# A change to a kernel

A Trainium2 kernel in raw Bass. Each change is traced through the code before it is run; then its result is given, and at the end why.

## The inputs

From the reference program:

~~~python
kernel_name = 'mk_gnn_resnorm_d2_gnn_r8_c187a4'
~~~

The reference program's inputs, by name, type and shape:

~~~text
x: float32 [12500, 64]
src: int32 [200000]
dst: int32 [200000]
edge_attr_16: float32 [200000, 16]
L0_gnn_W1: float32 [144, 64]
L0_gnn_b1: float32 [64]
L0_gnn_W2: float32 [144, 64]
L0_gnn_b2: float32 [64]
L0_gnn_W3: float32 [144, 64]
L0_gnn_b3: float32 [64]
L1_gnn_W1: float32 [64, 64]
L1_gnn_b1: float32 [64]
L1_gnn_W2: float32 [64, 64]
L1_gnn_b2: float32 [64]
~~~

## The kernel

This version passes the check below. Parts that the changes do not touch are left out, as marked.

~~~python
import itertools
from contextlib import ExitStack
import concourse.bass as bass
from concourse import mybir
F32 = mybir.dt.float32
BF16 = mybir.dt.bfloat16
FP8 = mybir.dt.float8e4
FP16 = mybir.dt.float16
U8 = mybir.dt.uint8
I32 = mybir.dt.int32
ALU = mybir.AluOpType
ACT = mybir.ActivationFunctionType
# ... lines 13 to 15 left out
def bass_gnn_resnorm(nc, x, src, dst, edge_attr, W, b, out):
    N, D = x.shape
    E, ED = edge_attr.shape
    P = 128
    TILES = 8
    GROUP = TILES * P
    GROUPS = -(-E // GROUP)
    GROUPS += GROUPS % 2
    WINDOW = 128
    WINDOWS = -(-N // WINDOW)
# ... lines 26 to 29 left out
    BATCH = TURN * TURNS
    BATCHES = -(-N // BATCH)
    NODES = max(BATCHES * BATCH, N - 1 + WINDOW, WINDOWS * WINDOW)
# ... lines 33 to 38 left out
    DENSE = 20
    SCATTERED = (DENSE * BATCH * E // N - GROUP) // (2 * GROUP) * 2
    LOOSE = GROUPS - SCATTERED
    BLOCKS = -(-N // P)
    CHUNKS = 7
    CHUNK = BLOCKS // CHUNKS
# ... lines 45 to 48 left out
    assert BLOCKS == CHUNK * CHUNKS and BLOCKS * P == BATCHES * BATCH and BATCHES == 4 * CHUNKS
# ... lines 50 to 57 left out
    SPAN = 4
    BINS = BATCH // SPAN
    PER_WINDOW = 16
    WIDTH = SPAN * PER_WINDOW
    COLUMNS = BLOCKS * SPAN
    PIECE = BLOCKS * WIDTH
    RING = 6
    BUILT = DENSE * CHUNKS
    assert CHUNKS * WIDTH == BATCH and COLUMNS <= 512
    POSITIONS = DENSE * CHUNKS
# ... lines 68 to 85 left out
    for plan in (first_plan, later_plan):
        plan.group_of = {q: i for i, q in enumerate(plan.group_at)}
        assert len(plan.group_of) == LOOSE
        plan.opens = {d: min(q for q, at in enumerate(plan.chunk_at) if at and at[0] == d) for d in range(DENSE)}
        plan.closes = {d: max(q for q, at in enumerate(plan.chunk_at) if at and at[0] == d) for d in range(DENSE)}
        plan.number = [sum(1 for at in plan.chunk_at[:q] if at) for q in range(plan.span)]
    UNITS = []
    for t in range(first_plan.span):
        if t < SCATTERED:
            UNITS.append((t, t, None))
        if t in first_plan.group_of:
            UNITS.append((t, SCATTERED + first_plan.group_of[t], first_plan.group_of[t]))
    assert sorted(g for _, g, _ in UNITS) == list(range(GROUPS))
    UNIT_OF_GROUP = {g: u for u, (_, g, _) in enumerate(UNITS)}
    EDGE_UNIT_AT = {t: u for u, (t, _, i) in enumerate(UNITS) if i is None}
    LOOSE_UNIT_AT = {t: u for u, (t, _, i) in enumerate(UNITS) if i is not None}
    ADDS_AFTER = list(itertools.accumulate(1 if i is None else 3 for _, _, i in UNITS))
    def units_needed(batch):
        return [UNIT_OF_GROUP[g] for g in range(SCATTERED if batch >= DENSE else 0, need_abs(batch))]
    def first_adds(batch):
        return ADDS_AFTER[max(units_needed(batch))]
    first_plan.start, later_plan.start = {}, {}
    ready = {}
    for batch in range(BATCHES):
        sums = max(UNITS[u][0] for u in units_needed(batch)) + 1
        ready[batch] = max(sums, first_plan.closes[batch] + 1) if batch < DENSE else sums
    at = 0
    for batch in sorted(range(BATCHES), key=lambda batch: ready[batch]):
        at = max(ready[batch], at + 4)
        first_plan.start[batch] = at
    for batch in range(BATCHES):
        later_plan.start[batch] = later_plan.closes[batch] + 1 if batch < DENSE else 0
        if groups_needed(batch):
            later_plan.start[batch] = max(later_plan.start[batch],
                                          later_plan.group_at[groups_needed(batch) - 1] + 1)
    for plan in (first_plan, later_plan):
        plan.order = sorted(range(BATCHES), key=lambda batch: plan.start[batch])
# ... lines 123 to 136 stand in the diff
        def pb(name):
            return ctx.enter_context(nc.psum_tensor(name, [P, 512], F32))
        def sem(name):
            return ctx.enter_context(nc.semaphore(name))
        table_x = nc.dram_tensor("table_x", (BATCHES * BATCH, ROW), BF16).ap()
        table_a = nc.dram_tensor("table_a", (BATCHES * BATCH, ROW), BF16).ap()
        table_b = nc.dram_tensor("table_b", (BATCHES * BATCH, ROW), BF16).ap()
        matrix = nc.dram_tensor("matrix", (DENSE * P, CHUNKS * PIECE), U8).ap()
        key_dram = nc.dram_tensor("key_dram", (SCATTERED * GROUP + P,), F32)
        cut_dram = nc.dram_tensor("cut_dram", (UPPER * P,), I32).ap()
        least_dram = nc.dram_tensor("least_dram", (1, GROUPS), F32).ap()
        wide_dram = nc.dram_tensor("wide_dram", (1, GROUPS), F32).ap()
        broken_dram = nc.dram_tensor("broken_dram", (1, P), F32).ap()
        tables = [table_x, table_a, table_b, table_a, table_b]
        key_flat = key_dram.ap()
        key_rows = key_flat.rearrange("(e o) -> e o", o=1)
# ... lines 153 to 160 left out
        cut_index = sb("cut_index", [BINS, DENSE], I32)
# ... lines 162 to 165 left out
        onehot = sb("onehot", [P, 2, TILES, WINDOW], BF16)
        count_16 = sb("count_16", [P, WINDOW], BF16)
        iota_x = sb("iota_x", [P, COLUMNS], FP16)
        ident = sb("ident", [P, P])
# ... lines 170 to 181 left out
        assert CHUNK * D == 2 * BATCH
# ... lines 183 to 186 left out
        far_onehot = work[:, 0, :, :].rearrange("p k c -> p (k c)")[:, 0:TILES * WINDOW // 2].bitcast(BF16)
        far_onehot = far_onehot.rearrange("p (j w) -> p j w", j=TILES)
        count_i = onehot[:, :, :, :].rearrange("p k j w -> p (k j w)").bitcast(I32)[:, 0:COLUMNS]
# ... lines 190 to 193 left out
        ring_words = RING * (P + COLUMNS) // 2
        ring = build[:, 0:ring_words].bitcast(BF16).rearrange("p (r c) -> p r c", r=RING)
        outside, x_i, lane_i, bin_i, lane_f0, lane_f1, x_f0, x_f1 = (
            build[:, ring_words + n * BINS:ring_words + (n + 1) * BINS] for n in range(8))
        key_i = outside.bitcast(I32)
        x_i, lane_i, bin_i = (of.bitcast(I32) for of in (x_i, lane_i, bin_i))
        lane_f, x_f = (lane_f0, lane_f1), (x_f0, x_f1)
        key_tile = build[0:BINS, ring_words + 8 * BINS:ring_words + 8 * BINS + P]
        assert ring_words + 8 * BINS + P <= 6 * BATCH
# ... lines 203 to 206 left out
        by_group, at = of_words(sums_own, 0, pairs, 2 * GROUP)
        by_group_f, at = of_words(sums_own, at, pairs, 2 * GROUP)
        hot_low, at = of_words(sums_own, 0, P, hot_words)
        at = max(at, 4 * GROUP)
        dst_i, at = of_words(sums_own, at, P, GROUPS * TILES)
        dst_f, at = of_words(sums_own, at, P, GROUPS * TILES)
        line_f, at = of_words(sums_own, at, P, LINE + HALO)
        key_f, at = of_words(sums_own, at, P, LINE + NEAR_HALO)
        step_f, at = of_words(sums_own, at, P, LINE + HALO)
        hot_high, at = of_words(sums_own, at, P, SAMPLES * UPPER // 2 + 1)
        low_f, at = of_words(sums_own, at, P, SAMPLES)
        high_f, at = of_words(sums_own, at, P, SAMPLES)
        high_i, at = of_words(sums_own, at, P, SAMPLES)
        hist, at = of_words(sums_own, at, P, UPPER)
        prefix_a, at = of_words(sums_own, at, P, UPPER)
        prefix_b, at = of_words(sums_own, at, P, UPPER)
        cuts, at = of_words(sums_own, at, P, UPPER)
        cuts_i, at = of_words(sums_own, at, P, UPPER)
        verdict, at = of_words(sums_own, at, P, 12)
        bounds, at = of_words(sums_own, at, pairs, 6)
        below, at = of_words(sums_own, at, P, P)
        ones, at = of_words(sums_own, at, P, P)
        pad, at = of_words(sums_own, at, 1, P)
        assert at <= NODES
        by_group, dst_i, cuts_i, high_i = (of.bitcast(I32) for of in (by_group, dst_i, cuts_i, high_i))
# ... lines 232 to 235 left out
        line_dst, at = of_words(spare, 0, P, LINE + HALO)
        line_src, at = of_words(spare, at, P, LINE + NEAR_HALO)
        bin_line, at = of_words(spare, at, P, LINE + NEAR_HALO)
        lane_line, at = of_words(spare, at, P, LINE + NEAR_HALO)
        near_32, at = of_words(spare, at, P, GROUPS * TILES)
        least_all, at = of_words(spare, at, P, GROUPS)
        assert at <= SLOTS * PIECE // 4
        line_dst, line_src, bin_line, lane_line = (of.bitcast(I32) for of in (line_dst, line_src, bin_line, lane_line))
        near_32 = near_32.rearrange("p (g j) -> p g j", j=TILES)
        count_far, at = of_words(spare, 0, P, WINDOW)
        far, at = of_words(spare, at, P, 2 * TILES)
        far = far.rearrange("p (k j) -> p k j", k=2)
        wide_row, at = of_words(spare, at, 1, GROUPS)
        wide_row = wide_row.bitcast(I32)
        index, at = of_words(spare, at, P, 2 * TILES)
# ... lines 251 to 255 left out
        low_bank = [pb(n) for n in ("window", "side", "conv", "dense_sum")]
        pair_bank = [ctx.enter_context(nc.psum_tensor(f"pair{k}", [P, 2, 512], F32)) for k in range(2)]
        window = [low_bank[0], pair_bank[0][:, 0, :]]
        side = [low_bank[1], pair_bank[0][:, 1, :]]
        conv = [low_bank[2], pair_bank[1][:, 0, :]]
        dense_sum = [low_bank[3], pair_bank[1][:, 1, :]]
        x_banks = low_bank
        names = ("dst_in group_in line_in weights_in const const_i cleared prep least_out least_in "
                 "near_ready onehot_ready summed added group_done edge_spread edge_rest edge_split "
# ... lines 265 to 271 left out
                 "key_landed key_turned decode_step decoded bin_hot bin_done evicted").split()
        S = {n: sem(n) for n in names}
# ... lines 274 to 281 left out
        def before(layer, layers=range(LAYERS)):
            return BATCHES * sum(1 for other in layers if other < layer)
        def reach(eng, s, value):
            if not (isinstance(value, int) and value <= 0):
                eng.wait_ge(s, value)
# ... lines 287 to 294 left out
        class Way:
# ... lines 296 to 301 left out
            def adds(self, layer):
                if self.uneven:
                    return GROUPS + 2 * layer * self.many
                return ADDS_AFTER[-1] + 2 * (layer - 1) * self.many
# ... lines 306 to 315 left out
        UNEVEN, EVEN = Way(True), Way(False)
# ... lines 317 to 324 left out
        def steps_at(stages, plan, q):
            for n, batch in enumerate(plan.order):
                if q - plan.start[batch] in stages:
                    stages[q - plan.start[batch]](n, n % 2, nodes_of(batch))
        def all_pairs(eng, group, start, stop):
            def pair_of(pair):
                for k in range(2):
                    group(pair * 2 + k, k)
# ... lines 333 to 335 left out
        LOAD_SLOT = [j % 2 if j < POSITIONS else j % SLOTS for j in range(LAYERS * POSITIONS)]
        LOAD_AFTER, LOAD_COUNT = [], []
        for j, slot in enumerate(LOAD_SLOT):
            earlier = [i for i in range(max(0, j - 2 * SLOTS), j) if LOAD_SLOT[i] == slot]
            LOAD_AFTER.append(earlier[-1] if earlier else None)
            LOAD_COUNT.append(sum(1 for i in range(j + 1) if LOAD_SLOT[i] == slot))
        def stores_of(layer, batches):
            place = {batch: n for n, batch in enumerate(PLANS[layer].order)}
# ... lines 344 to 349 left out
        def table_chunk(table, c):
            return table[c * CHUNK * P:(c + 1) * CHUNK * P, :].rearrange("(b l) d -> l b d", l=P)
        block = ctx.enter_context(nc.Block())
        @block.sync
        def _(sp):
# ... lines 355 to 384 left out
            for layer in range(LAYERS):
                for half in range(2):
                    c = slice(half * D, (half + 1) * D)
                    if layer < GCN1:
# ... lines 389 to 391 left out
                        for part in range(PARTS):
                            loads.append((edge_w[PART_AT[part]:PART_AT[part] + ED, layer, c],
# ... lines 394 to 398 left out
                    for to, of in loads:
                        sp.dma_start(to, of).then_inc(S["weights_in"], 16)
# ... lines 401 to 408 left out
            sp.dma_start(cut_index[:, :], cut_dram[0:DENSE * BINS].rearrange("(d p) -> p d", p=BINS),
# ... lines 410 to 420 left out
            def both_attributes(pair):
                for k in range(2):
                    attributes(pair * 2 + k, pair * 2 + k, k)
            def sources(layer, g, k):
# ... lines 425 to 427 left out
                of = src[bass.ds(g * GROUP, held * TILES)]
                sp.dma_start(index[0:held, k, :], of.rearrange("(p j) -> p j", j=TILES)).then_inc(fetched[k], 16)
# ... lines 430 to 446 left out
            def counts_load(j):
                layer, number = divmod(j, POSITIONS)
                batch, c = [at for at in PLANS[layer].chunk_at if at][number]
                slot = LOAD_SLOT[j]
# ... lines 451 to 455 left out
                elif LOAD_AFTER[j] is None:
                    for k in range(2):
                        sp.wait_ge(window_stored[k], 16 * len(range(k, BUILT, 2)))
                rows = matrix[batch * P:(batch + 1) * P, :].rearrange("l (v s) -> l v s", v=CHUNKS)
                sp.dma_start(counts[:, slot, :].bitcast(U8).rearrange("p (v s) -> p v s", v=CHUNKS),
                             rows[:, :, c * CHUNK * WIDTH:(c + 1) * CHUNK * WIDTH]).then_inc(counts_landed[slot], 16)
            def window_store(w):
                batch, v = divmod(w, CHUNKS)
                sp.wait_ge(S["evicted"], PER_WINDOW // 2 * (w + 1))
                sp.dma_start(matrix[batch * P:(batch + 1) * P, v * PIECE:(v + 1) * PIECE],
                             counts[:, 2 + w % 2, :].bitcast(U8)).then_inc(window_stored[w % 2], 16)
            def parts_load(layer, c):
                for k, value in enumerate(stores_of(layer - 1, batches_of(c))):
                    reach(sp, stored[k], value)
                sp.dma_start(parts[:, c * CHUNK:(c + 1) * CHUNK, :], table_chunk(tables[layer], c)
                             ).then_inc(parts_landed[c], 16)
            def stores_at(layer, q):
                plan = PLANS[layer]
                for n, batch in enumerate(plan.order):
                    if q - plan.start[batch] == STORE_STEP[layer]:
                        store_of(layer)(n, n % 2, nodes_of(batch), batch == BATCHES - 1)
            def first_attributes(t):
                for of, at in ((LOOSE_UNIT_AT, t + 1), (EDGE_UNIT_AT, t + 2)):
                    if at in of:
                        u = of[at]
                        attributes(u, UNITS[u][1], u % 2)
            sp.wait_ge(S["uneven_ready"], 1)
            is_uneven = sp.value_load(uneven[0:1, 0:1], min_val=0, max_val=1)
            with sp.If(is_uneven > 0):
# ... lines 485 to 487 left out
                for layer in range(LAYERS):
                    for g in range(2):
                        sources(layer, g, g)
                    rounds(sp, lambda pair: [sources(layer, pair * 2 + k, k) for k in range(2)], 1, GROUPS // 2 - 1)
# ... lines 492 to 499 left out
            with sp.If(is_uneven < 1):
# ... lines 501 to 503 left out
                for layer in range(LAYERS):
                    plan = PLANS[layer]
                    for q in range(plan.span):
# ... lines 507 to 509 left out
                        if layer == 0:
                            first_attributes(q)
                            if q < BUILT:
                                window_store(q)
                        at = q + (2 if layer == 0 else SLOTS)
                        until = layer * POSITIONS + (plan.number[at] + 1 if at < plan.span else
# ... lines 516 to 522 left out
                        if layer < LAYERS - 1 and c in EARLY:
                            sp.wait_ge(S["counts_used"], layer * POSITIONS + plan.number[q] + 1)
# ... lines 525 to 531 left out
        def _(pool):
# ... lines 533 to 538 left out
            pool.iota(count_i[:, 0:COLUMNS], pattern=[[1, COLUMNS]], base=0, channel_multiplier=0).then_inc(S["const_i"], 1)
# ... lines 540 to 545 left out
            def gather_keys(d):
                reach(pool, S["key_turned"], d)
                pool.indirect_dma_start(
                    out=key_tile[:, :], out_offset=None, in_=key_rows,
# ... lines 550 to 568 left out
            with pool.If(is_uneven < 1):
# ... lines 570 to 577 left out
                def gather_tile(i, j):
                    if i > 1 and j == 0:
                        pool.wait_ge(S["summed"], LOOSE_UNIT_AT[first_plan.group_at[i - 2]] + 1)
# ... lines 581 to 587 left out
                for t in range(-1, first_plan.span):
                    for of, at in ((LOOSE_UNIT_AT, t), (EDGE_UNIT_AT, t + 1)):
                        if at in of:
                            split_edges(of[at])
                    if t >= 0 and t + CHUNKS in TURN_AT:
                        gather_keys(TURN_AT[t + CHUNKS])
# ... lines 594 to 605 left out
        def _(act):
            def spread_edges(spent):
                def spread(u, k):
                    landings = u // 2 if isinstance(u, int) else (u - k) // 2
                    reach(act, edge_landed[k], landings * 16 + 16)
                    reach(act, spent, u - 1)
                    act.copy(edge_f[:, k, :, 0:ED], edge_in[:, k, :].rearrange("p (j d) -> p j d", d=ED)
                             ).then_inc(S["edge_spread"], 1)
                return spread
# ... lines 615 to 682 left out
            def load_x(c):
                first, last = c * CHUNK * P, min((c + 1) * CHUNK * P, N)
# ... lines 685 to 693 left out
            for c in range(CHUNKS):
                blocks = slice(c * CHUNK, (c + 1) * CHUNK)
                act.wait_ge(x_landed[c % 4], x_loads(c))
                act.copy(parts[:, blocks, 0:D], table_in[c % 4]).then_inc(S["x_high"], 1)
                for q in range(4):
                    first, last = c * CHUNK + q * 4, min(c * CHUNK + q * 4 + 4, (c + 1) * CHUNK)
# ... lines 700 to 706 left out
                if c + 4 < CHUNKS:
                    load_x(c + 4)
            act.wait_ge(S["keys_stored"], 16)
            act.wait_ge(S["cuts_in"], 16)
            act.wait_ge(S["uneven_ready"], 1)
            act.copy(sums_own[:, :], zeros[:, :].to_broadcast((P, NODES))).then_inc(S["zeroed"], 1)
            act.wait_ge(S["const"], CONSTANTS)
            act.wait_ge(S["weights_in"], 16 * WEIGHT_LOADS)
            is_uneven = act.value_load(uneven[0:1, 0:1], min_val=0, max_val=1)
            with act.If(is_uneven > 0):
                all_pairs(act, spread_edges(S["group_done"]), 0, GROUPS // 2)
                for layer in range(LAYERS):
                    step_of = whole_phase(stages(UNEVEN, layer))
                    step_of(0)
                    rounds(act, step_of, 1, HALF)
            with act.If(is_uneven < 1):
# ... lines 723 to 735 stand in the diff
                    for k, value in enumerate(stores_of(layer - 1, batches_of(c))):
                        reach(act, stored[k], value)
                    act.dma_start(parts[:, c * CHUNK:(c + 1) * CHUNK, :], table_chunk(tables[layer], c)
                                  ).then_inc(parts_landed[c], 16)
                spread(0, 0)
                for t in range(first_plan.span):
                    steps_at(stages(EVEN, 0), first_plan, t)
# ... lines 743 to 757 stand in the diff
                    for q in range(POSITIONS):
                        if q < trail(layer - 1):
                            steps_at(stages(EVEN, layer - 1), last, last.span + q)
                            for c in LATE:
                                finished = max(last.start[n] for n in batches_of(c)) + STORE_STEP[layer - 1] + 1
                                if q == max(finished - last.span, 0):
                                    late_parts(layer, c)
                        steps_at(stages(EVEN, layer), later_plan, q)
                for q in range(trail(LAYERS - 1)):
                    steps_at(stages(EVEN, LAYERS - 1), later_plan, POSITIONS + q)
        @block.vector
        def _(dve):
            dve.memset(by_group[96:pairs, :], -1).then_inc(S["cleared"], 1)
            dve.memset(line_src[96:P, LINE:LINE + NEAR_HALO], NOWHERE).then_inc(S["cleared"], 1)
            dve.memset(dst_i[:, FULL * TILES:GROUPS * TILES], -1).then_inc(S["cleared"], 1)
            dve.memset(index_all[:, LOOSE - 1, :], 0).then_inc(S["cleared"], 1)
# ... lines 774 to 780 left out
            dve.tensor_scalar(ident[:, :], count_i[:, 0:P], 0.0, None, ALU.is_equal).then_inc(S["const"], 1)
            dve.tensor_scalar(below[:, :], count_i[:, 0:P], 0.0, None, ALU.is_gt).then_inc(S["const"], 1)
            dve.wait_ge(S["const"], 3)
            dve.tensor_scalar(center.rearrange("p (h j) -> p h j", h=2),
                              ident[D:2 * D, D:2 * D].unsqueeze(1).to_broadcast((D, 2, D)),
# ... lines 786 to 789 left out
            dve.tensor_copy(iota_x[:, :], count_i[:, 0:COLUMNS]).then_inc(S["const"], 1)
# ... lines 791 to 795 left out
            pair = "p (k e) -> p k e"
# ... lines 797 to 799 left out
            dve.tensor_reduce(bounds[:, 2:4], by_group_f.rearrange(pair, k=2), AX.X, ALU.max).then_inc(S["prep"], 1)
# ... lines 801 to 805 left out
            dve.tensor_reduce(bounds[:, 0:2], held.rearrange(pair, k=2), AX.X, ALU.min).then_inc(S["prep"], 1)
# ... lines 807 to 809 left out
            dve.tensor_scalar(bounds[:, 4:6], bounds[:, 2:4], float(WINDOW), None, ALU.is_ge).then_inc(S["prep"], 1)
# ... lines 811 to 831 left out
            then(dve.tensor_scalar(line_dst, line_dst, SPAN - 1, None, ALU.bitwise_and))
            then(dve.scalar_tensor_tensor(out=key_f, in0=line_src, scalar=float(SPAN), in1=line_dst[:, near_own],
# ... lines 834 to 840 left out
            dve.tensor_copy(hist, pair_bank[0][:, 0, 0:UPPER]).then_inc(S["hist_held"], 1)
            dve.wait_ge(S["prefix_ready"], 1)
            then(dve.memset(prefix_a[:, 0:1], 0.0))
            then(dve.tensor_copy(prefix_a[:, 1:UPPER], pair_bank[1][:, 0, 0:UPPER - 1]))
            of, to = prefix_a, prefix_b
            shift_by = 1
            while shift_by < UPPER:
                then(dve.tensor_copy(to[:, 0:shift_by], of[:, 0:shift_by]))
                then(dve.tensor_tensor(to[:, shift_by:UPPER], of[:, shift_by:UPPER], of[:, 0:UPPER - shift_by], ALU.add))
                of, to = to, of
                shift_by *= 2
            then(dve.tensor_tensor(cuts, pair_bank[1][:, 1, 0:UPPER], of, ALU.add))
# ... lines 853 to 900 left out
            for c in range(CHUNKS):
                blocks = slice(c * CHUNK, (c + 1) * CHUNK)
# ... lines 903 to 918 left out
            def spread(targets):
                return targets.unsqueeze(2).to_broadcast((P, TILES, WINDOW))
            def each(row):
                return row.unsqueeze(1).to_broadcast((P, TILES, WINDOW))
            def add_edges(bank, at, done, column=0):
                to = edge_resid[0:WIDE, bass.ds(at, WINDOW)]
                dve.tensor_tensor(to, bank[0:WIDE, column:column + WINDOW], to, ALU.add).then_inc(done, 1)
            def add_rows(bank, at, done, count_before):
                to = sums_own[0:D, bass.ds(at, WINDOW)]
                dve.tensor_tensor(to, bank[0:D, 0:WINDOW], to, ALU.add).then_inc(done, 1)
                dve.wait_ge(done, count_before + 1)
                dve.tensor_tensor(to, bank[D:2 * D, 0:WINDOW], to, ALU.add).then_inc(done, 1)
            def group_place(g):
                return dve.value_load(least_row[0:1, bass.ds(g, 1)], min_val=0, max_val=N - 1)
            def add(way, layer, g, k):
                held = g if layer is None else way.adds(layer) + g * 2
                reach(dve, S["summed"], (0 if layer is None else way.first(layer)) + g + 1)
                reach(dve, S["added"], held)
                at = group_place(g if layer is None else way.origin + g)
                if layer is None:
# ... lines 939 to 949 stand in the diff
                    add_edges(window[0], at, S["added"], WINDOW)
                    add_rows(window[0], at, S["added"], held + 1)
            def add_far(layer, g):
                per = 2 if layer is None else 3
                held = g + 1 if layer is None else UNEVEN.adds(layer) + g * 2 + 2
                first = 0 if layer is None else UNEVEN.first(layer)
                wide = dve.value_load(wide_row[0:1, bass.ds(g, 1)], min_val=0, max_val=1)
                with dve.If(wide > 0):
                    reach(dve, S["added"], held)
                    dve.tensor_scalar(far[:, 0, :], of_group(near_32, g), least_all[:, bass.ds(g, 1)], 1.0,
                                      ALU.add, ALU.add).then_inc(S["far_prep"], 1)
                    dve.tensor_scalar(far[:, 1, :], of_group(near_32, g), float(WINDOW), None,
                                      ALU.is_ge).then_inc(S["far_prep"], 1)
                    dve.tensor_scalar(count_far[:, :], count_16[:, :], 1.0, None, ALU.add).then_inc(S["far_prep"], 1)
                    dve.wait_ge(S["far_prep"], 3)
# ... lines 965 to 967 left out
                    with dve.Fori(0, WINDOWS) as w:
                        dve.wait_ge(S["far_added"], w * per + per)
                        dve.tensor_tensor(far_onehot[:, :, :], each(count_far[:, :]), spread(far[:, 0, :]),
                                          ALU.is_equal).then_inc(S["far_onehot"], 1)
                        dve.wait_ge(S["far_summed"], w + 1)
                        dve.tensor_scalar(count_far[:, :], count_far[:, :], float(WINDOW), None,
                                          ALU.add).then_inc(S["far_added"], 1)
                        if layer is None:
                            add_edges(side[0], w * WINDOW, S["far_added"])
                        else:
                            add_rows(side[0], w * WINDOW, S["far_added"], w * per + per + 1)
# ... lines 979 to 983 left out
            def hot_group(spent, u, g, k):
                reach(dve, spent, u - 1)
                dve.tensor_tensor(onehot[:, k, :, :], each(count_16[:, :]), spread(of_group(near, g)),
# ... lines 987 to 1007 left out
            def last_sums(layer):
                add(UNEVEN, layer, GROUPS - 1, 1)
                add_far(layer, GROUPS - 1)
                dve.wait_ge(S["added"], GROUPS if layer is None else UNEVEN.adds(layer + 1))
# ... lines 1012 to 1101 left out
            dve.wait_ge(S["zeroed"], 2)
            is_uneven = dve.value_load(uneven[0:1, 0:1], min_val=0, max_val=1)
            with dve.If(is_uneven > 0):
                all_pairs(dve, uneven_edges, 0, GROUPS // 2)
                last_sums(None)
                for layer in range(LAYERS):
                    if layer:
                        dve.wait_ge(S["cleared_sums"], layer * BATCHES)
                    all_pairs(dve, uneven_group(layer), 0, GROUPS // 2)
                    last_sums(layer)
                    step_of = whole_phase(stages(UNEVEN, layer))
                    step_of(0)
                    rounds(dve, step_of, 1, HALF)
            with dve.If(is_uneven < 1):
                done = [0]
                def next_step(ins):
                    ins.then_inc(S["decode_step"], 1)
# ... lines 1119 to 1125 stand in the diff
                    next_step(dve.tensor_scalar(x_i, key_i, 511, None, ALU.bitwise_and))
                    next_step(dve.tensor_scalar(lane_i, key_i, 9, P - 1, ALU.logical_shift_right, ALU.bitwise_and))
                    next_step(dve.tensor_scalar(bin_i, key_i, 16, None, ALU.logical_shift_right))
                    next_step(dve.tensor_copy(x_f[d % 2], x_i))
                    first = d * BINS % P
                    middle = min(BINS, P - first)
                    for begin, end, of in ((0, middle, first), (middle, BINS, first - P)):
                        if begin < end:
                            next_step(dve.scalar_tensor_tensor(
                                out=outside[:, begin:end], in0=bin_i[:, begin:end], scalar=-float(of),
                                in1=count_16[:, begin:end], op0=ALU.add, op1=ALU.not_equal))
                    next_step(dve.scalar_tensor_tensor(out=lane_f[d % 2], in0=outside, scalar=float(2 * P),
                                                       in1=lane_i, op0=ALU.mult, op1=ALU.add))
                def hot_bin(t, i):
                    d, v = divmod(t, CHUNKS)
                    b = v * PER_WINDOW + i
                    number = t * PER_WINDOW + i
                    slot = number % RING
                    reach(dve, S["bin_done"], number - RING + 1)
                    dve.tensor_scalar(ring[:, slot, 0:P], count_16[:, :], lane_f[d % 2][:, b:b + 1], None,
                                      ALU.is_equal).then_inc(S["bin_hot"], 1)
                    dve.tensor_scalar(ring[:, slot, P:P + COLUMNS], iota_x[:, :], x_f[d % 2][:, b:b + 1], None,
                                      ALU.is_equal).then_inc(S["bin_hot"], 1)
                def four_bins(t, i):
                    if t < BUILT:
                        for j in range(4):
                            hot_bin(t, 4 * i + j)
                def unit(u):
                    hot_group(S["summed"], u, UNITS[u][1], u % 2)
                def add_dense(layer, batch, added):
                    to = sums_own[0:D, nodes_of(batch)]
                    D0 = layer * DENSE + batch
                    plan = PLANS[layer]
                    reach(dve, S["counts_used"], layer * POSITIONS + plan.number[plan.closes[batch]] + 1)
                    reach(dve, S["added"], added)
                    bank = dense_sum[0 if layer == 0 else D0 % 2]
                    dve.tensor_tensor(to, bank[0:D, 0:BATCH], to, ALU.add).then_inc(S["dense_added"], 1)
                    dve.wait_ge(S["dense_added"], D0 * 2 + 1)
                    dve.tensor_tensor(to, bank[D:2 * D, 0:BATCH], to, ALU.add).then_inc(S["dense_added"], 1)
                    dve.wait_ge(S["dense_added"], D0 * 2 + 2)
                def adds_at(layer, q, added):
                    for batch in range(DENSE):
# ... lines 1168 to 1191 stand in the diff
                    for q in range(POSITIONS):
                        if q < trail(layer - 1):
                            adds_at(layer - 1, last.span + q, added)
                        if q == later_plan.group_at[0]:
                            dve.wait_ge(S["cleared_sums"], layer * BATCHES)
                        if q - 1 in later_plan.group_of:
                            i = later_plan.group_of[q - 1]
                            add(EVEN, layer, i, i % 2)
                            added = EVEN.adds(layer) + 2 * i + 2
                        if q + 1 in later_plan.group_of:
                            i = later_plan.group_of[q + 1]
                            hot_group(S["summed"], EVEN.first(layer) + i, SCATTERED + i, i % 2)
                        adds_at(layer, q, added)
                        if q < trail(layer - 1):
                            steps_at(stages(EVEN, layer - 1), last, last.span + q)
                        steps_at(stages(EVEN, layer), later_plan, q)
                for q in range(trail(LAYERS - 1)):
                    adds_at(LAYERS - 1, POSITIONS + q, added)
                    steps_at(stages(EVEN, LAYERS - 1), later_plan, POSITIONS + q)
        @block.tensor
        def _(pe):
            pe.wait_ge(S["const"], CONSTANTS)
            for c in range(CHUNKS):
                pe.wait_ge(x_landed[c % 4], x_loads(c))
                for q in range(4):
                    reach(pe, S["x_taken"], 4 * (c - 1) + q + 1)
                    blocks = range(q * 4, min(q * 4 + 4, CHUNK))
                    for i in blocks:
                        ins = pe.transpose(x_banks[q][0:D, (i - q * 4) * P:(i - q * 4 + 1) * P],
                                           table_in[c % 4][:, i, :], ident[:, :])
                    ins.then_inc(S["x_turned"], 1)
                if c == 1:
                    pe.wait_ge(S["hist_hot"], 2)
                    for i in range(SAMPLES):
                        ins = pe.matmul(pair_bank[0][:, 0, 0:UPPER], hot_low[:, i, :], hot_high[:, i, :],
# ... lines 1227 to 1229 left out
                    pe.matmul(pair_bank[1][:, 0, 0:UPPER], ones, hist, start=True, stop=True)
                    pe.matmul(pair_bank[1][:, 1, 0:UPPER], below, hist, start=True, stop=True
# ... lines 1232 to 1236 left out
            def edge_sums(bank, k, hot, column=0):
                for j in range(TILES):
                    ins = pe.matmul(bank[0:D, column:column + WINDOW], edge_bits[:, k, j * WIDE:j * WIDE + D], hot[:, j, :],
                                    start=j == 0, stop=j == TILES - 1)
                return ins
            def high_sums(bank, k, hot, rows):
                for j in range(TILES):
                    pe.matmul(bank[:, 0:WINDOW], row_parts[:, rows, j, 0:2 * D], hot[:, j, :], start=j == 0, stop=False)
            def low_sums(bank, k, hot, rows):
                for j in range(TILES):
                    column = slice((j % 2) * D, (j % 2 + 1) * D)
                    ins = pe.matmul(bank[column, 0:WINDOW], row_parts[:, rows, j, 2 * D:3 * D], hot[:, j, :],
# ... lines 1249 to 1265 left out
            def sums(layer):
                def group(g, k):
                    first = 0 if layer is None else UNEVEN.first(layer)
                    reach(pe, S["onehot_ready"], first + g + 1)
                    if layer is None:
                        reach(pe, S["added"], g - 1)
                        reach(pe, S["edge_split"], g + 1)
                    else:
                        reach(pe, S["added"], UNEVEN.adds(layer) + g * 2 - 2)
# ... lines 1275 to 1279 left out
            def stages(way, layer):
# ... lines 1281 to 1284 left out
                def gate(n):
# ... lines 1286 to 1290 left out
                    if layer == 0:
                        reach(pe, S["added"], first_adds(batch))
                    elif groups_needed(batch):
                        reach(pe, S["added"], EVEN.adds(layer) + 2 * groups_needed(batch))
                def degree(n, k, nodes):
                    if way.single(layer):
                        reach(pe, S["added"], first_adds(PLANS[0].order[n]))
# ... lines 1298 to 1332 left out
                def turn_result(n, k, nodes):
                    reach_alone(pe, S["result_ready"], base + n + 1)
                    for q in range(TURNS):
                        ins = pe.transpose(side[bank[k]][0:TURN, q * D:(q + 1) * D], h_stage[:, k, q * TURN:(q + 1) * TURN],
                                           ident[0:D, 0:D])
                    ins.then_inc(S["turned_ready"], 1)
                return {0: {0: degree, 1: convolve, 2: turn_result},
                        1: {0: degree_and_convolve, 1: turn_result},
                        LN1: {0: convolve, 1: centre, 2: variance, 4: turn_result},
                        GCN1: {0: degree_and_convolve, 2: turn_result},
                        LN2: {0: degree_and_convolve, 2: centre, 3: variance, 5: turn_result}}[layer]
            is_uneven = pe.value_load(uneven[0:1, 0:1], min_val=0, max_val=1)
            with pe.If(is_uneven > 0):
                all_pairs(pe, sums(None), 0, GROUPS // 2)
                for layer in range(LAYERS):
                    if layer:
                        pe.wait_ge(S["result_ready"], before(layer))
                        pe.wait_ge(S["part_rest"], before(layer))
                    all_pairs(pe, sums(layer), 0, GROUPS // 2)
                    pe.wait_ge(S["sums_done"], layer + 2)
                    step_of = whole_phase(stages(UNEVEN, layer))
# ... lines 1354 to 1380 stand in the diff
                    slot = LOAD_SLOT[layer * POSITIONS + PLANS[layer].number[q]]
                    first = q == PLANS[layer].opens[batch] and i == 0
                    pe.matmul(dense_of(layer, batch), parts[:, c * CHUNK + i, 0:2 * D],
                              counts_of(slot, i), start=first, stop=False)
                def dense_of(layer, batch):
                    bank = dense_sum[0 if layer == 0 else (layer * DENSE + batch) % 2]
                    return bank[:, 0:BATCH].rearrange("p (v c) -> p v c", c=WIDTH)
                def counts_of(slot, i):
                    held = counts[:, slot, :].rearrange("p (v b c) -> p v b c", v=CHUNKS, b=CHUNK)
                    return held[:, :, i, :]
                def chunk_ready(layer, q):
                    plan = PLANS[layer]
                    batch, c = plan.chunk_at[q]
                    j = layer * POSITIONS + plan.number[q]
                    D0 = layer * DENSE + batch
                    if batch == 0:
                        reach(pe, parts_landed[c], 16 * layer)
                        pe.wait_ge(S["x_low"], c + 1)
                    pe.wait_ge(counts_landed[LOAD_SLOT[j]], LOAD_COUNT[j] * 16)
                    if q == plan.opens[batch]:
                        reach(pe, S["dense_added"], 2 * (D0 if layer == 0 else max(D0 - 1, DENSE)))
                def chunk_low(layer, q):
                    plan = PLANS[layer]
                    batch, c = plan.chunk_at[q]
                    slot = LOAD_SLOT[layer * POSITIONS + plan.number[q]]
                    for i in range(CHUNK):
                        column = slice((i % 2) * D, (i % 2 + 1) * D)
                        ins = pe.matmul(dense_of(layer, batch)[column, :, :], parts[:, c * CHUNK + i, 2 * D:3 * D],
                                        counts_of(slot, i), start=False,
                                        stop=q == plan.closes[batch] and i >= CHUNK - 2)
                    ins.then_inc(S["counts_used"], 1)
                def first_position(t):
                    has_chunk = first_plan.chunk_at[t] is not None
                    if t in TURN_AT:
                        turn_keys(TURN_AT[t])
                    if t in EDGE_UNIT_AT:
                        u = EDGE_UNIT_AT[t]
                        pe.wait_ge(S["onehot_ready"], u + 1)
                        pe.wait_ge(S["edge_split"], u + 1)
# ... lines 1420 to 1432 stand in the diff
                        i = UNITS[loose][2]
                        pe.wait_ge(S["onehot_ready"], loose + 1)
                        pe.wait_ge(S["edge_split"], loose + 1)
                        if i:
                            reach(pe, S["added"], ADDS_AFTER[LOOSE_UNIT_AT[first_plan.group_at[i - 1]]])
                        pe.wait_ge(landed[i % 2], (i // 2 + 1) * TILES * 16)
                        high_sums(window[0], k, onehot[:, k, :, :], i % 2)
                    if has_chunk:
                        chunk_low(0, t)
                    if loose is not None:
                        low_sums(window[0], k, onehot[:, k, :, :], i % 2)
                        edge_sums(window[0], k, onehot[:, k, :, :], WINDOW).then_inc(S["summed"], 1)
                def position(layer, q):
                    chunk_ready(layer, q)
                    for i in range(CHUNK):
                        chunk_high(layer, q, i)
                    if q in later_plan.group_of:
                        g = later_plan.group_of[q]
                        k = g % 2
                        pe.wait_ge(S["onehot_ready"], EVEN.first(layer) + g + 1)
                        reach(pe, S["added"], EVEN.adds(layer) + max(2 * g - 2, 0))
# ... lines 1454 to 1462 left out
                pe.wait_ge(S["evicted"], BUILT * PER_WINDOW // 2)
# ... lines 1464 to 1476 left out
def kernel(**inputs):
# ... lines 1478 to 1483 left out
    for name in _INS:
        a = _np.ascontiguousarray(inputs[name])
        arrays[f"in_{name}_dram"] = a
        args.append(nc.dram_tensor(f"in_{name}_dram", a.shape, _mybir.dt.from_np(a.dtype), kind="ExternalInput").ap())
# ... lines 1488 to 1491 left out
~~~

## The check

Each version is built for the chip and then run in the instruction-level simulator with its race detector on. The run must end, and the outputs must be finite and agree with the reference within bounds. A version can fail by a data race, a semaphore race, a deadlock, NaN or inf, wrong values, a read of memory that it has not written, or a refusal by the build. The simulator fills memory that was never written with NaN and refuses most reads of bytes that still belong to an earlier tile. The race detector takes semaphore waits and drains, with what follows from them, as order. Queue order serves between TensorE's matmuls and transposes, except in the row-tile case below; on another engine it does not order a compute instruction's write after an earlier compute instruction's read, whatever the distance. It also counts as data races, when nothing orders them, two engines on one PSUM bank and 32-partition quadrant, reads included; two matmuls from different row tiles of one tiling mode into one bank and quadrant; and two Pool instructions in which different Q7 cores both read or both write the same 16 partitions, the cores being counted from each operand's start partition. A wait on an engine's compute instruction covers its earlier compute instructions. Most reads of SBUF or PSUM bytes last written under another tensor's name are refused, padding included.

## Change 1, to the kernel above

~~~diff
--- before.py
+++ after.py
@@ -123,14 +123,7 @@
     PLANS = [first_plan] + [later_plan] * (LAYERS - 1)
     def trail(layer):
         return max(PLANS[layer].start.values()) + STORE_STEP[layer] + 3 - PLANS[layer].span
-    PAIRS = []
     TURN_AT = {CHUNKS * d - 3: d for d in range(1, DENSE)}
-    PAIRS.append(("keys", 0))
-    for t in range(BUILT):
-        if t in TURN_AT:
-            PAIRS.append(("keys", TURN_AT[t]))
-        PAIRS.extend(("bins", t * PER_WINDOW // 2 + i) for i in range(PER_WINDOW // 2))
-    PAIR_OF = {use: u for u, use in enumerate(PAIRS)}
     with ExitStack() as ctx:
         def sb(name, shape, dt=F32):
             return ctx.enter_context(nc.sbuf_tensor(name, shape, dt))
@@ -723,13 +716,12 @@
                 spread = spread_edges(S["summed"])
                 def evict(number):
                     w, i = divmod(number, PER_WINDOW // 2)
-                    use = PAIR_OF["bins", number]
                     to = counts[:, 2 + w % 2, :].rearrange("p (b g i c) -> p i b g c", b=BLOCKS, i=2, c=SPAN)
                     act.wait_ge(S["bin_done"], 2 * number + 2)
                     if i == 0:
                         reach(act, window_stored[w % 2], 16 * (w // 2))
                     act.copy(to[:, :, :, i, :],
-                             pair_bank[use % 2][:, :, 0:COLUMNS].rearrange("p i (b c) -> p i b c", c=SPAN),
+                             pair_bank[number % 2][:, :, 0:COLUMNS].rearrange("p i (b c) -> p i b c", c=SPAN),
                              saturate=False).then_inc(S["evicted"], 1)
                 def late_parts(layer, c):
                     act.wait_ge(S["counts_used"], layer * POSITIONS)
@@ -743,15 +735,11 @@
                     if t < BUILT:
                         for i in range(2):
                             evict(t * PER_WINDOW // 2 + i)
-                    if t in LOOSE_UNIT_AT:
-                        spread(LOOSE_UNIT_AT[t], LOOSE_UNIT_AT[t] % 2)
+                    for of, at in ((LOOSE_UNIT_AT, t), (EDGE_UNIT_AT, t + 1)):
+                        if at in of:
+                            spread(of[at], of[at] % 2)
                     if t < BUILT:
-                        for i in range(2, 5):
-                            evict(t * PER_WINDOW // 2 + i)
-                    if t + 1 in EDGE_UNIT_AT:
-                        spread(EDGE_UNIT_AT[t + 1], EDGE_UNIT_AT[t + 1] % 2)
-                    if t < BUILT:
-                        for i in range(5, 8):
+                        for i in range(2, 8):
                             evict(t * PER_WINDOW // 2 + i)
                 for layer in range(1, LAYERS):
                     last = PLANS[layer - 1]
@@ -939,11 +927,10 @@
                     add_edges(window[k], at, S["added"])
                 else:
                     add_rows(window[k], at, S["added"], held)
-            def add_unit(u):
+            def add_unit(u, at):
                 held = ADDS_AFTER[u - 1] if u else 0
                 dve.wait_ge(S["summed"], u + 1)
                 reach(dve, S["added"], held)
-                at = group_place(UNITS[u][1])
                 if UNITS[u][2] is None:
                     add_edges(window[0], at, S["added"], 2 * WINDOW)
                 else:
@@ -1119,7 +1106,7 @@
                     done[0] += 1
                     dve.wait_ge(S["decode_step"], done[0])
                 def decode(d):
-                    turned_keys = pair_bank[PAIR_OF["keys", d] % 2][:, 0, 0:BINS]
+                    turned_keys = low_bank[0][:, 3 * WINDOW:3 * WINDOW + BINS]
                     dve.wait_ge(S["key_turned"], d + 1)
                     dve.tensor_copy(key_i, turned_keys).then_inc(S["decoded"], 1)
                     dve.wait_ge(S["decoded"], d + 1)
@@ -1168,24 +1155,29 @@
                         if PLANS[layer].closes[batch] + 1 == q:
                             add_dense(layer, batch, added)
                 added = 0
+                places = {}
                 decode(0)
                 unit(0)
+                places[0] = group_place(UNITS[0][1])
                 for t in range(first_plan.span):
+                    four_bins(t, 0)
                     adds_at(0, t, added)
-                    four_bins(t, 0)
-                    if t in TURN_AT:
-                        decode(TURN_AT[t])
                     four_bins(t, 1)
                     for of, at in ((LOOSE_UNIT_AT, t - 1), (EDGE_UNIT_AT, t)):
                         if at in of:
-                            add_unit(of[at])
+                            add_unit(of[at], places.pop(of[at]))
                             added = ADDS_AFTER[of[at]]
                     if t in LOOSE_UNIT_AT:
                         unit(LOOSE_UNIT_AT[t])
                     four_bins(t, 2)
                     if t + 1 in EDGE_UNIT_AT:
                         unit(EDGE_UNIT_AT[t + 1])
+                    for of, at in ((LOOSE_UNIT_AT, t), (EDGE_UNIT_AT, t + 1)):
+                        if at in of:
+                            places[of[at]] = group_place(UNITS[of[at]][1])
                     four_bins(t, 3)
+                    if t in TURN_AT:
+                        decode(TURN_AT[t])
                     steps_at(stages(EVEN, 0), first_plan, t)
                 for layer in range(1, LAYERS):
                     last = PLANS[layer - 1]
@@ -1354,27 +1346,19 @@
                     step_of(0)
                     rounds(pe, step_of, 1, HALF)
             with pe.If(is_uneven < 1):
-                def pair_free(use):
-                    if use > 1:
-                        what, number = PAIRS[use - 2]
-                        if what == "bins":
-                            pe.wait_ge(S["evicted"], number + 1)
-                        else:
-                            pe.wait_ge(S["decoded"], number + 1)
                 def turn_keys(d):
-                    use = PAIR_OF["keys", d]
                     pe.wait_ge(S["key_landed"], 16 * (d + 1))
-                    pair_free(use)
-                    pe.transpose(pair_bank[use % 2][:, 0, 0:BINS], key_tile[:, :], ident[0:BINS, 0:BINS]
+                    reach(pe, S["decoded"], d)
+                    pe.transpose(low_bank[0][:, 3 * WINDOW:3 * WINDOW + BINS], key_tile[:, :], ident[0:BINS, 0:BINS]
                                  ).then_inc(S["key_turned"], 1)
                 def sum_bin(t, i):
                     number = t * PER_WINDOW + i
-                    use = PAIR_OF["bins", number // 2]
+                    pair = number // 2
                     slot = number % RING
                     if number % 2 == 0:
-                        pair_free(use)
+                        reach(pe, S["evicted"], pair - 1)
                     pe.wait_ge(S["bin_hot"], 2 * number + 2)
-                    pe.matmul(pair_bank[use % 2][:, number % 2, 0:COLUMNS], ring[:, slot, 0:P],
+                    pe.matmul(pair_bank[pair % 2][:, number % 2, 0:COLUMNS], ring[:, slot, 0:P],
                               ring[:, slot, P:P + COLUMNS], start=True, stop=True).then_inc(S["bin_done"], 1)
                 def chunk_high(layer, q, i):
                     batch, c = PLANS[layer].chunk_at[q]
@@ -1420,13 +1404,13 @@
                         if t - 1 in EDGE_UNIT_AT:
                             reach(pe, S["added"], ADDS_AFTER[EDGE_UNIT_AT[t - 1]])
                         edge_sums(window[0], u % 2, onehot[:, u % 2, :, :], 2 * WINDOW).then_inc(S["summed"], 1)
-                    if has_chunk:
-                        chunk_ready(0, t)
                     for i in range(PER_WINDOW):
                         if t < BUILT:
                             sum_bin(t, i)
-                        if has_chunk and i < CHUNK:
-                            chunk_high(0, t, i)
+                        if has_chunk and i == PER_WINDOW - CHUNK:
+                            chunk_ready(0, t)
+                        if has_chunk and i >= PER_WINDOW - CHUNK:
+                            chunk_high(0, t, i - (PER_WINDOW - CHUNK))
                     loose = LOOSE_UNIT_AT.get(t)
                     if loose is not None:
                         k = loose % 2
~~~

### Trace

1. Hunks in order.
   - H1 drops `PAIRS` and `PAIR_OF`; `TURN_AT` stays.
   - H2 (ACT `evict`): the bank becomes `pair_bank[number % 2]`.
   - H3 (ACT loop): both spreads come after evictions 0 and 1, then evictions 2 to 7.
   - H4 (`add_unit`) takes the register `at` as an argument.
   - H5 (DVE `decode`) reads `low_bank[0][:, 3 * WINDOW:3 * WINDOW + BINS]`.
   - H6 (DVE loop): `four_bins(t, 0)` precedes `adds_at`, `group_place` is hoisted into `places`, and `decode` moves to after `four_bins(t, 3)`.
   - H7 (PE): `pair_free` goes. `turn_keys` waits `decoded >= d` and writes `low_bank[0]`. `sum_bin` waits `evicted >= pair - 1`.
   - H8 (PE): `chunk_ready` and the `chunk_high` calls start at bin `PER_WINDOW - CHUNK`.

2. Sizes. `WIDTH = 4 * 16 = 64`, so `BATCH = 7 * 64 = 448` and `BINS = 112`. `BATCHES = 28` and `BLOCKS = 98`, so `CHUNK = 14` and `BUILT = 140`. The key columns are 384 to 495 of `low_bank[0]`, inside the 512-column bank. Row sums use 0:128, loose edge sums 128:256 and scattered edge sums 256:384, so no bytes overlap. The transpose is fp32 from a [112, 128] tile to [128, 112], which is legal. `low_bank[0]` is also `window[0]`: one bank, with the key tile in all four quadrants.

3. H2 and H7, bins. Pair p uses bank p % 2 and waits `evicted >= p - 1`, which means pairs 0 to p-2 are out. For p = 2 that is 1, pair 0, the previous user of bank 0. For p = 1119 it is 1118, pairs 0 to 1117. `evict` reads the same parity after `bin_done >= 2 * number + 2`. This closes.

4. H3. Spreads wait on `summed >= u - 1` and on edge landings. At t, ACT first needs `bin_done` up to 16t + 4, which comes from DVE's `four_bins(t, 0)` and the PE. PE gets those bins without needing the spread for unit t+1. The loose spread of t is needed by PE only after the bins. PE pair p asks only for eviction p-2, and for t's third pair (p = 8t+2) that is eviction 8t, ahead of the spreads. For pair 8t+4 eviction 8t+2 follows the spreads, whose `summed >= u - 1` names units of earlier positions, or for u = edge t+1 the unit two before, at most the edge unit of t, summed at the top of position t. No cycle.

5. H6 and H8, a deadlock? PE at t runs `sum_bin(t, 0..2)`, then `chunk_ready`, which may wait `dense_added`. DVE runs `four_bins(t, 0)` first; `hot_bin(t, 3)` asks `bin_done >= 16t - 2`, from the preceding position. Then `adds_at` waits `counts_used` for a close at t-1, already issued by PE. Chunk indices run i - 2 = 0 to 13, all 14. No cycle.

6. H4 and H6, registers. `places[0]` is loaded before the loop. At iteration t the places for loose t and edge t+1 are loaded, and are popped in iteration t+1. Every unit is loaded once and popped once; the row read is `least_row`, as before. This closes.

7. H7, the transpose against DVE reads of `window[0]`. Take t = 4, d = 1. Could the transpose meet the add of edge unit 3? PE has already passed `sum_bin(3, 15)`, which waits `bin_hot >= 128`. DVE raises that in `four_bins(3, 3)`, after the add of iteration 3, and a wait on an engine's compute instruction covers its earlier compute instructions, so this is ordered. Could it meet the add of a loose unit of position 3, done in DVE iteration 4? That add follows `four_bins(4, 1)`, whose `hot_bin(4, 7)`, number 71, waits `bin_done >= 66`. Bins 64 and 65 follow the transpose in PE order, so the transpose comes first. Ordered on this side.

8. Accumulation bits. The Trainium skill's PSUM page says a first matmul clears the bits of the whole bank on the written quadrants. `turn_keys` stands at the head of `first_position`, when position 3's groups in the bank have ended. Finished sums keep their data, so no partial sum is damaged.

9. H5, the other direction: what holds PE off the bank while `decode(1)` reads it at the end of DVE iteration 4? DVE order there: unit 4 added, `unit(LOOSE_UNIT_AT[4])` if any, `four_bins(4, 2)`, `unit(EDGE_UNIT_AT[5])`, `four_bins(4, 3)`, then
   `dve.tensor_copy(key_i, turned_keys)`.
   PE after its last bin, number 79, has waited only `bin_hot >= 160`, raised before the copy. At position 5 (not in `TURN_AT`) PE does
   `pe.wait_ge(S["onehot_ready"], u + 1)`, met by the `unit` before the copy;
   `pe.wait_ge(S["edge_split"], u + 1)`, from the ACT spread and Pool split;
   `reach(pe, S["added"], ADDS_AFTER[EDGE_UNIT_AT[t - 1]])`, met by the add before `four_bins(4, 2)`;
   then `edge_sums(window[0], ..., 2 * WINDOW)`, a write of partitions 0:D of `low_bank[0]`. Bins of position 5, whose `bin_hot` would cover the copy, come after `edge_sums`.

10. Does an indirect path close step 9? The ACT spread of edge 5 stands after evictions 32 and 33, needing `bin_done >= 68`, all before the copy. Pool's `gather_keys` waits `key_turned`, a PE count, not `decoded`. The only PE wait on `decoded` printed is in `turn_keys`, at t = 11 next. A chunk at position 4 would wait for counts or `dense_added`, and `adds_at` of iteration 4 precedes the decode. Node stages cannot serve at t = 4: a dense batch needs its chunks, which need the pieces stored over positions 0 to 6, and other batches need all `SCATTERED` groups. So nothing orders the copy before PE's write.

11. Middle and last turns. With a loose unit at t in `TURN_AT`, `high_sums(window[0], ...)`, over all 128 partitions, can meet the same copy after the bins of t; its waits are also raised earlier. d = 0 is safe, since `unit(0)` follows `decode(0)` and PE needs `onehot_ready >= 1`. The last turn is t = 130. The edge case needs a scattered unit at t+1 = 5, which `SCATTERED`, 138 for these inputs, gives.

12. Before the loop, `turn_keys(0)` writes the bank that was `x_banks[0]`. Whether PE has waited for the last evacuation there depends on lines left out, so nothing is claimed.

13. Weighing. The removed design kept keys in the pair ring, where `pair_free` waited on `decoded` before that bank was used again. The new place shares a bank with the window sums, and no window matmul waits on `decoded`. Columns are disjoint, so values would likely stand, but the PSUM page counts a TensorE write against a VectorE read of one bank and quadrant as a collision even at disjoint columns, and the check counts it as a data race. The forecast is a bank race, first around t = 4 to 5 between `decode(1)` and a `window[0]` matmul.

Verdict before the run: it fails with a data race (chance of passing: 7 in 100).

### Result

The version failed with a data race.

~~~text
PsumBankConflict: PSUM bank conflict (core 0): PE WRITE(window) and the earlier DVE READ(window) both use PSUM bank 0, partitions 0-31, and nothing orders them: the earlier instruction is DVE instruction #311 and engine PE is only synchronized with DVE instructions through #310.
Prior Instruction I-20959 : DVE TensorCopy wait:S[key_turned]>=2 out=[dt.int32@work_set+1560:[[3584, 128], [1, 112]]] in=[dt.float32@window_set+384:[[512, 128], [1, 112]]]  update:S[decoded]++1
Current Instruction I-41224 :  PE Matmult wait:S[landed0]>=128 out=[dt.float32@window_set:[[512, 128], [1, 128]]] in=[dt.bfloat16@onehot_set+1024:[[2048, 128], [1, 128]], dt.bfloat16@row_parts_set:[[3072, 128], [1, 128]]] start_tensor_calc=True stop_tensor_calc=False tile_size=(128, 128) tile_position=(0, 0) 
~~~

## Trying a fix

Step 11 found this case, with step 9's missing order. `key_turned>=2` marks the copy of `decode(1)`, DVE #311, while PE is covered only through #310. `landed0>=128` with 128 output columns marks `high_sums` for loose group 0. PE must wait on `decoded` after the turn position's bins.

~~~diff
--- before.py
+++ after.py
@@ -1412,4 +1412,6 @@
                         if has_chunk and i >= PER_WINDOW - CHUNK:
                             chunk_high(0, t, i - (PER_WINDOW - CHUNK))
+                    if t in TURN_AT:
+                        pe.wait_ge(S["decoded"], TURN_AT[t] + 1)
                     loose = LOOSE_UNIT_AT.get(t)
                     if loose is not None:
~~~

The wait puts every copy of a turned key tile before the loose sums of its position and before `edge_sums` of the next. It closes no cycle: the last bin already waits for `four_bins(t, 3)`, and the copy after it needs only `key_turned`, raised at the head of the position. All turns, 4 to 130, lie below `BUILT`, 140. The main risk is a second fault in the moved spreads, `group_place` loads or left-out lines. Chance of passing: 85 in 100.

The patched version passed the check.

The run confirms that the one `decoded` wait ends the race and builds no deadlock; the patched version was not run on a chip. It cures the fault and keeps the change whole. Besides the forbidden overlap with `high_sums`, it rules out the harmless overlap of the copy with PE's `chunk_low` at turn positions, which writes another bank. "every copy of a turned key tile" is too wide: the wait serves d = 1 to 19, and `decode(0)` is ordered by `unit(0)`.

## Why change 1 failed

The deciding rule, in the message and on the Trainium skill's PSUM page, goes by bank and quadrant, so disjoint columns do not help. Before the change `pair_free` waited on `decoded` before the keys' bank was used again, and `window[0]` held no keys. By that page a chip could give wrong results: if the two accesses overlap in time, that raises `PSUM_COLLISION`, and colliding reads mostly get wrong data (not run).

The trace in hindsight. The forecast was right. Steps 9 and 11 decided it; step 11 holds the pair reported. Step 10 is false in "other batches need all `SCATTERED` groups": `units_needed` starts at `SCATTERED` for `batch >= DENSE`, so those batches need only loose groups. They still cannot start by t = 4 if, as is likely, the first loose sum is the write reported. The result settles that no left-out wait orders the copy before that matmul. Step 9's edge pair at t = 5 is a second case of the same fault (not run alone); the patched version closes it with the same `decoded` wait, since PE passes it in position 4. Step 12 rested on left-out lines.

To carry over. When a small PSUM result is moved into spare columns of a bank that other groups use, check that every later TensorE write to that bank and quadrant is ordered before or after the read of that result, directly or through other waits, and not only the next write to the same columns. Check too that the write of the result is ordered against other engines' accesses to that bank and quadrant.
